# A change to a kernel

A Trainium2 kernel in raw Bass. Each change is traced through the code before it is run; then its result is given, and at the end why.

## The inputs

From the reference program:

~~~python
kernel_name = 'mk_flamingo_gated_d2_seqx_r4_9b6004'
~~~

The reference program's inputs, by name, type and shape:

~~~text
x: float32 [8, 256, 512]
ctx_2048: float32 [8, 256, 512]
g_xattn: float32 [2]
g_ffn: float32 [2]
L0_xattn_q_w: float32 [512, 512]
L0_xattn_q_b: float32 [512]
L0_xattn_k_w: float32 [512, 512]
L0_xattn_k_b: float32 [512]
L0_xattn_v_w: float32 [512, 512]
L0_xattn_v_b: float32 [512]
L0_xattn_k_img_w: float32 [512, 512]
L0_xattn_k_img_b: float32 [512]
L0_xattn_v_img_w: float32 [512, 512]
L0_xattn_v_img_b: float32 [512]
L0_xattn_o_w: float32 [512, 512]
L0_xattn_o_b: float32 [512]
L0_xattn_norm_q_w: float32 [512]
L0_xattn_norm_k_w: float32 [512]
L0_xattn_norm_k_img_w: float32 [512]
L0_ffn_w_gate: float32 [2048, 512]
L0_ffn_w_up: float32 [2048, 512]
L0_ffn_w_down: float32 [512, 2048]
L0_ffn_ln_weight: float32 [2048]
L1_xattn_Wq: float32 [512, 2048]
L1_xattn_Wk: float32 [512, 2048]
L1_xattn_Wv: float32 [512, 2048]
L1_xattn_Wo: float32 [2048, 512]
L1_ffn_ln1_w: float32 [512]
L1_ffn_ln2_w: float32 [512]
L1_ffn_kv_d_w: float32 [512, 128]
L1_ffn_q_d_w: float32 [512, 128]
L1_ffn_k_u_w: float32 [128, 256]
L1_ffn_v_u_w: float32 [128, 512]
L1_ffn_q_u_w: float32 [128, 256]
L1_ffn_rope_k_w: float32 [512, 256]
L1_ffn_rope_q_w: float32 [128, 256]
L1_ffn_o_w: float32 [512, 512]
L1_ffn_sh_gate: float32 [512, 256]
L1_ffn_sh_up: float32 [512, 256]
L1_ffn_sh_down: float32 [256, 512]
L1_ffn_r_gate: float32 [7, 512, 256]
L1_ffn_r_up: float32 [7, 512, 256]
L1_ffn_r_down: float32 [7, 256, 512]
L1_ffn_router_w: float32 [512, 7]
L1_ffn_router_b: float32 [7]
~~~

## The kernel

This version passes the check below. Parts that the changes do not touch are left out, as marked.

~~~python
from contextlib import ExitStack
import numpy as np
import concourse.bass as bass
from concourse import mybir
ALU = mybir.AluOpType
ACT = mybir.ActivationFunctionType
AX = mybir.AxisListType
F32 = mybir.dt.float32
F32R = mybir.dt.float32r
BF16 = mybir.dt.bfloat16
I32 = mybir.dt.int32
U32 = mybir.dt.uint32
P = 128
BATCH, SEQ, D = 8, 256, 512
TOK = BATCH * SEQ
TILES = TOK // P
TB = SEQ // P
C = D // P
NH = 16
ROUND = 12582912.0
# ... lines 21 to 30 left out
def wait_apart(eng, sem, value, begun):
    eng.wait_ge(sem, value)
    eng.wait_ge(begun, 1)
class Chain:
    def __init__(self, eng, sem, begun):
        self.eng, self.sem, self.begun, self.base, self.n = eng, sem, begun, 0, 0
    def turn(self, base):
        self.base, self.n = base, 0
    def step(self, ins):
        ins.then_inc(self.sem, 1)
        self.n += 1
    def wait(self):
        self.eng.wait_ge(self.sem, self.base + self.n)
def inverse_sqrt(dve, chain, out, var, tmp):
    chain.step(dve.tensor_scalar(out.bitcast(I32), var.bitcast(I32), -0.5, 1597463007.0, ALU.mult, ALU.add))
    for _ in range(3):
        chain.wait()
        chain.step(dve.tensor_tensor(tmp, out, out, ALU.mult))
        chain.wait()
        chain.step(dve.scalar_tensor_tensor(tmp, tmp, -0.5, var, ALU.mult, ALU.mult))
        chain.wait()
        chain.step(dve.scalar_tensor_tensor(out, tmp, 1.5, out, ALU.add, ALU.mult))
INVERSE_SQRT_STEPS = 10
class Norm:
    def __init__(self, nc, tag, x, begun, place, stats=None):
        self.x, self.begun, self.given = x, begun, stats is not None
        self.agg, self.var, self.rstd, self.tmp = (
            place(nc.sbuf_tensor(f"{tag}_ln_{n}", [P, TILES, *shape], F32))
            for n, shape in (("agg", (2,)), ("var", ()), ("rstd", ()), ("tmp", ())))
        self.stats = stats if self.given else place(nc.sbuf_tensor(f"{tag}_ln_stats", [P, TILES, 6], F32))
        self.stats_done, self.steps = nc.alloc_semaphore(f"{tag}_ln_stats_done"), nc.alloc_semaphore(f"{tag}_ln_steps")
    def find_spread(self, dve, chain, first, end):
        part = slice(first, end)
        if not self.given:
            with dve.Fori(first, end) as n:
                dve.bn_stats(self.stats[:, bass.ds(n, 1), :].rearrange("p o n -> p (o n)"), tile_of(self.x, n)).then_inc(self.stats_done, 1)
            dve.wait_ge(self.stats_done, end)
        for n in range(first, end):
            ins = dve.bn_aggr(self.agg[:, n, :], self.stats[:, n, :])
        chain.step(ins)
        chain.wait()
        chain.step(dve.tensor_scalar(self.var[:, part], self.agg[:, part, 1], LN_EPS, None, ALU.add))
        chain.wait()
        inverse_sqrt(dve, chain, self.rstd[:, part], self.var[:, part], self.tmp[:, part])
        chain.wait()
    def normalised(self, dve, out, n):
        return dve.tensor_scalar(out, tile_of(self.x, n), self.agg[:, bass.ds(n, 1), 0:1].rearrange("p o e -> p (o e)"),
                                 self.rstd[:, bass.ds(n, 1)], ALU.subtract, ALU.mult)
class Picks:
    def __init__(self, nc, ctx):
        def sb(name, shape, dt=F32):
            return ctx.enter_context(nc.sbuf_tensor(f"picks_{name}", shape, dt, side="right"))
# ... lines 83 to 92 stand in the diff
    return x[:, bass.ds(n, 1), :].rearrange("p o n -> p (o n)")
def chunks(bank):
    return bank.rearrange("p (c q) -> p c q", c=C)
class Attention:
    def __init__(self, nc, ctx, tag, begun, ident, units, scale, turned_buffers, causal=False):
        self.begun, self.ident, self.units, self.scale, self.buffers = begun, ident[:, :], units, scale, turned_buffers
        self.groups = units // TB
        self.causal = causal
        def sb(name, shape, dt=F32):
            return ctx.enter_context(nc.sbuf_tensor(f"{tag}_{name}", shape, dt))
        self.prob = sb("prob", [P, 2, 4, SEQ])
        self.prob_t = sb("prob_t", [P, turned_buffers, TB, 4, SEQ])
        self.peak, self.neg_peak, self.mass, self.inv_mass = (sb(n, [P, 2, 4]) for n in ("peak", "neg_peak", "mass", "inv_mass"))
        self.s_ps = ctx.enter_context(nc.psum_tensor(f"{tag}_s_ps", [P, 4, SEQ], F32))
        self.t_ps = ctx.enter_context(nc.psum_tensor(f"{tag}_t_ps", [P, TB, 512], F32))
        self.o_ps = ctx.enter_context(nc.psum_tensor(f"{tag}_o_ps", [P, 2, 512], F32))
        def sem(name):
            return nc.alloc_semaphore(f"{tag}_{name}")
        self.s_ready, self.peak_found, self.peak_done, self.exp_done = sem("s_ready"), sem("peak_found"), sem("peak_done"), sem("exp_done")
        self.mass_inverted, self.prob_done, self.t_ready = sem("mass_inverted"), sem("prob_done"), sem("t_ready")
        self.turned0, self.turned1 = sem("turned0"), sem("turned1")
        self.o_ready, self.o_hi_done, self.o_lo_done = sem("o_ready"), sem("o_hi_done"), sem("o_lo_done")
# ... lines 115 to 129 left out
    def find_peak(self, dve, b, u, scale=None):
        n, w = b * self.units + u, self.keys(u)
        for half in range(2):
# ... lines 133 to 135 left out
            dve.tensor_reduce(peak, self.s_ps[:, js, 0:w], AX.X, ALU.max).then_inc(self.peak_found, 1)
            dve.wait_ge(self.peak_found, 2 * n + (half + 1))
            if scale is None:
                ins = dve.tensor_scalar(neg_peak, peak, -self.scale, None, ALU.mult)
            else:
                ins = dve.tensor_scalar(neg_peak, peak, scale, -1.0, ALU.mult, ALU.mult)
            ins.then_inc(self.peak_done, 1)
    def exponentials(self, act, b, u, scale=None):
        n, w = b * self.units + u, self.keys(u)
        act.wait_ge(self.t_ready, at(b, TB * self.units, TB * (u - 1)))
        for j in range(4):
            if j % 2 == 0:
                act.wait_ge(self.peak_done, 2 * n + (j // 2 + 1))
            ins = act.activation(self.prob[:, u % 2, j, 0:w], self.s_ps[:, j, 0:w], ACT.Exp, bias=self.neg_peak[:, u % 2, j:j + 1],
                                 scale=self.scale if scale is None else scale, accum_out=self.mass[:, u % 2, j:j + 1])
            if j % 2 == 1:
                ins.then_inc(self.exp_done, 1)
    def invert_mass(self, dve, b, u):
        n = b * self.units + u
        for half in range(2):
            js = slice(2 * half, 2 * half + 2)
            dve.wait_ge(self.exp_done, 2 * n + (half + 1))
            dve.reciprocal(self.inv_mass[:, u % 2, js], self.mass[:, u % 2, js]).then_inc(self.mass_inverted, 1)
# ... lines 159 to 202 left out
    def output_low(self, dve, b, g, to, high, of):
        dve.wait_ge(self.o_hi_done, b * self.groups + g + 1)
        dve.tensor_tensor(to, of, f32(high), ALU.subtract).then_inc(self.o_lo_done, 1)
def image_attention(nc, x_res, ident, begun, x_dram, ctx_t, w_t, rows, gate, handed, picks):
# ... lines 207 to 209 left out
    QB, KB, VB, OB, NQ, NK = range(6)
# ... lines 211 to 218 left out
    with ExitStack() as ctx:
        def sb(name, shape, dt=F32):
            return ctx.enter_context(nc.sbuf_tensor(f"{tag}_{name}", shape, dt))
        def sem(name):
            return nc.alloc_semaphore(f"{tag}_{name}")
# ... lines 224 to 230 left out
        gate_sb, gain = sb("gate_sb", [P, 1]), sb("gain", [P, 1])
        ctx_f = sb("ctx_f", [P, C, SEQ])
        ctx_hi, ctx_lo = sb("ctx_hi", [P, C, SEQ], F32R), sb("ctx_lo", [P, C, SEQ], F32R)
        xt_hi, xt_lo = sb("xt_hi", [P, C, SEQ], F32R), sb("xt_lo", [P, C, SEQ], F32R)
        xn, qf, kf = sb("xn", [P, TB, D]), sb("qf", [P, TB, D]), sb("kf", [P, TB, D])
        qt_hi, qt_lo = sb("qt_hi", [P, C, SEQ], F32R), sb("qt_lo", [P, C, SEQ], F32R)
# ... lines 237 to 243 stand in the diff
        eps = sb("eps", [P, TB])
        neg_peak = sb("neg_peak", [P, TB, P])
        peak_t = sb("peak_t", [P, SEQ], F32R)
        pick_f = early_raw[:, 0, 0:2, :].rearrange("p a (b n) -> p (a b) n", b=2)
        stats, agg = sb("stats", [P, TB, 6]), sb("agg", [P, TB, 2])
# ... lines 249 to 252 left out
        raw_v = early_raw[:, :, :, :].rearrange("p a j s -> p (a j s)").rearrange("p (c n) -> p c n", c=C)
        raw = prob[:, :, :, :, :].rearrange("p a j t s -> p a (j t s)").rearrange("p a (c n) -> p a c n", c=C)
        s_ps = ctx.enter_context(nc.psum_tensor(f"{tag}_s_ps", [P, 4, TB, SEQ], F32))
# ... lines 256 to 264 left out
        row_done, gain_done, eps_done = sem("row_done"), sem("gain_done"), sem("eps_done")
# ... lines 266 to 268 left out
        xn_done, xt_hi_done, k_hat_done, q_hat_done = sem("xn_done"), sem("xt_hi_done"), sem("k_hat_done"), sem("q_hat_done")
        kt_hi_done, qt_hi_done, k_squared, q_squared = sem("kt_hi_done"), sem("qt_hi_done"), sem("k_squared"), sem("q_squared")
        s_ready, peak_done, st_ready, exp_done = sem("s_ready"), sem("peak_done"), sem("st_ready"), sem("exp_done")
        mass_half, w_ready = sem("mass_half"), sem("w_ready")
# ... lines 273 to 278 stand in the diff
        TURNS = range(-2, BATCH)
        FIRST_PLACES = (("q0", 1), ("q1", 1), ("v0", 1), ("v1", 1))
        PLACES = (("mt", 0), ("xt0", 1), ("v0", 1), ("xt1", 1), ("mean", -1), ("q0", 1), ("q1", 1), ("m0", 0), ("v1", 1), ("kt0", 1),
                  ("kt1", 1), ("n0", 0), ("qt0", 1), ("qt1", 1), ("m1", 0), ("k0", 2), ("n1", 0), ("k1", 2), ("o0", 0), ("o1", 0))
        use_of = {("xt0", 0): 0, ("xt1", 0): 1}
# ... lines 284 to 308 left out
        def await_ready(eng, name, s):
            eng.wait_ge(ring_ready, use_of[name, s] + 1)
# ... lines 311 to 313 left out
        def _(sp):
# ... lines 315 to 322 left out
            sp.dma_start(gate_sb[:, :], gate).then_inc(gate_in, 16)
# ... lines 324 to 331 left out
            def load_piece(k):
# ... lines 333 to 339 left out
                sp.dma_start(piece(k), handed.w_dram[n // PER_WEIGHT][:, cols]).then_inc(piece_in[r], 16)
# ... lines 341 to 375 left out
        def _(pool):
            def context_low(s):
# ... lines 378 to 380 left out
                pool.tensor_tensor(ctx_lo[:, :, :], ctx_f[:, :, :], f32(ctx_hi[:, :, :]), ALU.subtract).then_inc(ctx_lo_done, 1)
            def add_row(s):
                pool.wait_ge(xn_done, TB * s + TB)
                for t in range(TB):
                    ins = pool.tensor_tensor(x_res[:, s * TB + t, :], x_res[:, s * TB + t, :], row[:, OB, :], ALU.add)
                ins.then_inc(row_added, 1)
            def output_low(i, h):
                pool.wait_ge(o_hi_done, 2 * i + h + 1)
                pool.tensor_tensor(o_lo[:, 2 * h:2 * h + 2, :], o_f[:, :, :], f32(o_hi[:, 2 * h:2 * h + 2, :]),
                                   ALU.subtract).then_inc(o_lo_done, 1)
# ... lines 391 to 393 left out
            pool.memset(shifts[:, 1:2], -ROUND).then_inc(consts_done, 1)
# ... lines 395 to 405 left out
            for r in range(2):
# ... lines 407 to 410 left out
                ins = pool.memset(share[:, r, 1 - r:2 - r], 0.0)
            ins.then_inc(spread_done, 1)
            context_low(0)
            pool.wait_ge(w_hi_done[WV], 1)
            pool.tensor_tensor(w_lo[WV][:, :, :], raw_v, f32(w_hi[WV][:, :, :]), ALU.subtract).then_inc(w_lo_done[WV], 1)
# ... lines 416 to 624 left out
        def _(act):
# ... lines 626 to 684 left out
            def next_weights(i, place):
                for k in steps_of(i, place):
# ... lines 687 to 692 left out
                    else:
# ... lines 694 to 697 left out
                        act.activation(of, of, ACT.Identity, bias=shifts[:, 0:1], scale=inv_mean[:, w:w + 1]).then_inc(shifted, 1)
                        act.wait_ge(shifted, n + 1)
                        act.activation(of.bitcast(BF16)[:, 0:PIECE], of, ACT.Sign, bias=shifts[:, 1:2]).then_inc(rounded, 1)
# ... lines 701 to 710 left out
            act.activation(gain[:, :], gate_sb[:, :], ACT.Tanh).then_inc(gain_done, 1)
            for i in TURNS:
# ... lines 713 to 753 left out
                if now:
                    output_raw(i, 1)
                next_weights(i, 3)
# ... lines 757 to 765 stand in the diff
            def find_spread(s):
                kx_chain.turn((CHAIN + 2) * s)
                if here(s):
                    kx_chain.step(spread(s))
            def spread(s):
                dve.wait_ge(x_in[s - 4] if s >= 4 else (x_in0, x_in1, x_rest)[min(s, 2)], 16)
                for t in range(TB):
                    dve.bn_stats(stats[:, t, :], x_res[:, s * TB + t, :]).then_inc(stats_done, 1)
                dve.wait_ge(stats_done, TB * s + TB)
                for t in range(TB):
                    ins = dve.bn_aggr(agg[:, t, :], stats[:, t, :])
                return ins
            def normalise(s):
                if s > 0:
                    await_ready(dve, "xt1", s - 1)
                for t in range(TB):
                    dve.tensor_scalar(xn[:, t, :], x_res[:, s * TB + t, :], agg[:, t, 0:1], kx_rstd[:, TB + t:TB + t + 1],
                                      ALU.subtract, ALU.mult).then_inc(xn_done, 1)
            def key_scales(s):
                if here(s + 1):
                    kx_chain.wait()
                    dve.tensor_scalar(kx_var[:, TB:], agg[:, :, 1], LN_EPS, None, ALU.add)
                if s >= 0:
                    dve.wait_ge(k_squared, TB * s + TB)
                    ins = dve.scalar_tensor_tensor(kx_var[:, 0:TB], k_sum[:, :], 1.0 / D, eps[:, :], ALU.mult, ALU.add)
                else:
                    ins = dve.memset(kx_var[:, 0:TB], 1.0)
                kx_chain.step(ins)
                kx_chain.wait()
                inverse_sqrt(dve, kx_chain, kx_rstd[:, :], kx_var[:, :], kx_tmp[:, :])
                kx_chain.wait()
# ... lines 797 to 800 left out
            def query_scales(s):
                dve.wait_ge(q_squared, TB * s + TB)
                q_chain.turn(CHAIN * s + s)
                q_chain.step(dve.scalar_tensor_tensor(q_var[:, :], q_sum[:, :], 1.0 / D, eps[:, :], ALU.mult, ALU.add))
                q_chain.wait()
                inverse_sqrt(dve, q_chain, q_rstd[:, :], q_var[:, :], q_tmp[:, :])
                q_chain.wait()
# ... lines 808 to 819 left out
            def low(name, s, t, to, high, done):
                dve.wait_ge(done, TB * s + t + 1)
                cols = slice(t * P, (t + 1) * P)
                dve.tensor_tensor(to[:, :, cols], chunks(bank_of(f"{name}{t}", s)), f32(high[:, :, cols]),
                                  ALU.subtract).then_inc(free_of(f"{name}{t}", s), 1)
            def find_peak(s, c):
# ... lines 826 to 828 left out
                dve.tensor_reduce(neg_peak[:, :, c::HD].rearrange("p t j -> p j t"), s_ps[:, :, :, :], AX.X, ALU.max,
                                  negate=True).then_inc(peak_done, 1)
            def invert(i, h):
# ... lines 832 to 834 left out
                dve.reciprocal(inv_mass[:, :], bank_of(f"m{h}", i)[:, 0:SEQ]).then_inc(free_of(f"m{h}", i), 1)
# ... lines 836 to 840 left out
            def add_to_x(i, t):
                await_ready(dve, f"o{t}", i)
                dve.wait_ge(row_added, i + 1)
                x = x_res[:, i * TB + t, :]
                dve.scalar_tensor_tensor(x, bank_of(f"o{t}", i), gain[:, 0:1], x, ALU.mult, ALU.add).then_inc(free_of(f"o{t}", i), 1)
# ... lines 846 to 852 stand in the diff
                                  ALU.add).then_inc(free_of("mean", 0), 1)
                await_free(dve, "mean", 0)
                dve.tensor_scalar(handed.w_mean[:, :], total[:, :], 1.0 / (D * 2048), 1e-5, ALU.mult, ALU.max).then_inc(mean_steps, 2)
                dve.wait_ge(mean_steps, 2)
                dve.reciprocal(inv_mean[:, :], handed.w_mean[:, :]).then_inc(mean_steps, 1)
            dve.wait_ge(eps_done, 1)
            find_spread(0)
# ... lines 860 to 868 left out
            for i in TURNS:
                now, nxt, after = here(i), here(i + 1), here(i + 2)
                if i == -1:
                    dve.wait_ge(row_done, 1)
                if i >= 0 and nxt:
# ... lines 874 to 879 stand in the diff
                if i == 1:
                    mean_magnitudes()
                if nxt:
                    find_spread(i + 2)
# ... lines 884 to 892 left out
                if i == -1:
                    value(i + 1, 0)
                    dve.wait_ge(gain_done, 1)
                    dve.tensor_scalar(row[:, OB, :], row[:, OB, :], gain[:, 0:1], None, ALU.mult).then_inc(row_done, 1)
# ... lines 897 to 932 left out
def quantised_ffn(nc, x_res, ident, begun, handed, ln_row, gate, cross, cross_w):
# ... lines 934 to 937 left out
    with ExitStack() as ctx:
        def sb(name, shape, dt=F32):
            return ctx.enter_context(nc.sbuf_tensor(f"b_{name}", shape, dt))
# ... lines 941 to 952 stand in the diff
        junk = sb("junk", [P, 512], BF16)
        x_peak, x_scale = sb("x_peak", [P, TB]), sb("x_scale", [P, TB])
        up_scale, gate_scale = sb("up_scale", [P, 2, TB]), sb("gate_scale", [P, 2, TB])
# ... lines 956 to 963 left out
        d_ps = ctx.enter_context(nc.psum_tensor("b_d_ps", [P, 512], F32))
        gate_in, lnw_in, gain_done, ident_done = sem("gate_in"), sem("lnw_in"), sem("gain_done"), sem("ident_done")
        cross_in, cross_hi_done, cross_stats = sem("cross_in"), sem("cross_hi_done"), sem("cross_stats")
        steps, spread_found, centred, xn_done, spread_x, xq_done, xt_ready, xqt_done = (
            sem(n) for n in ("steps", "spread_found", "centred", "xn_done", "spread_x", "xq_done", "xt_ready", "xqt_done"))
        g_ready, u_ready, sg_done, h_done, hw_done, squared = (sem(n) for n in ("g_ready", "u_ready", "sg_done", "h_done", "hw_done", "squared"))
        spread_h, hq_done, ht_ready, ht_copied, d_ready, x_done, scales_done, down_done = (
            sem(n) for n in ("spread_h", "hq_done", "ht_ready", "ht_copied", "d_ready", "x_done", "scales_done", "down_done"))
# ... lines 972 to 980 left out
        def _(sp):
            sp.dma_start(gate_sb[:, :], gate).then_inc(gate_in, 16)
# ... lines 983 to 987 left out
        def _(pool):
            def weight(n, k):
                pool.wait_ge(h_done, n * NB + k + 1)
                if k == 0 and n >= 2:
                    pool.wait_ge(hq_done, n - 1)
# ... lines 993 to 999 stand in the diff
                for t in range(TB):
                    n = j * TB + t
                    pool.wait_ge(centred, n - 1)
                    pool.tensor_tensor(xn[:, t, :], xc[:, t, :], norm_of.rstd[:, n:n + 1].to_broadcast([P, D]), ALU.mult).then_inc(xn_done, 1)
# ... lines 1004 to 1011 left out
                    normalise((n + 3) // 2)
            pool.wait_ge(cross_hi_done, 1)
            pool.tensor_tensor(cross.wq_lo[:, :, :], cross.raw[:, 0], f32(cross.wq_hi[:, :, :]), ALU.subtract)
# ... lines 1015 to 1022 stand in the diff
                mm.then_inc(xt_ready, 1)
            def up(n, k):
                if k == 0:
                    pe.wait_ge(xqt_done, n // 2 + 1)
                m = n * NB + k
                for ps, w, free, ready in ((g_ps, w_gate, sg_done, g_ready), (u_ps, w_up, h_done, u_ready)):
                    if m >= 2:
                        pe.wait_ge(free, m - 1)
                    for c in range(C):
                        mm = pe.matmul(ps[:, k % 2, :], xqt[:, n // 2 % 2, c, n % 2, :], w[:, c, quarter(k)], start=c == 0, stop=c == C - 1)
# ... lines 1033 to 1058 left out
                    up(n, 2)
                    up(n, 3)
                if tile(n - 2):
                    down(n - 2)
# ... lines 1063 to 1069 stand in the diff
                act.wait_ge(xt_ready, j + 1)
                if j >= 2:
                    act.wait_ge(u_ready, 2 * (j - 1) * NB)
                act.activation(xqt[:, j % 2], xt_ps[:, :, :, :], ACT.Copy).then_inc(xqt_done, 1)
            def silu(n, k):
                m = n * NB + k
                if k == 0:
                    act.wait_ge(scales_done, n // 2 + 1)
# ... lines 1078 to 1080 left out
                act.activation(sg[:, k % 2, :], g_ps[:, k % 2, :], ACT.Silu, scale=gate_scale[:, n // 2 % 2, n % 2:n % 2 + 1]).then_inc(sg_done, 1)
# ... lines 1082 to 1087 left out
            def round_h(n):
# ... lines 1089 to 1091 left out
                act.activation(hq[:, n % 2, :], hw[:, n % 2, :], ACT.Copy, bias=-ROUND).then_inc(hq_done, 1)
            def copy_h(n, half):
                act.wait_ge(ht_ready, 2 * n + half + 1)
                if half == 0 and n > 0:
                    act.wait_ge(d_ready, n)
# ... lines 1097 to 1104 stand in the diff
                    silu(n, 1)
                    square(n, 0)
                if tile(n - 2):
                    copy_h(n - 2, 0)
# ... lines 1109 to 1119 left out
                if n % 2 == 0 and tile(n + 2):
                    round_x((n + 2) // 2)
                if n == TILES:
                    act.wait_ge(cross_in, 32)
                    act.activation(cross.wq_hi[:, :, :], cross.raw[:, 0], ACT.Copy).then_inc(cross_hi_done, 1)
        @block.vector
# ... lines 1126 to 1132 stand in the diff
                chain.wait()
                chain.step(dve.reciprocal(x_scale[:, :], x_peak[:, :]))
                dve.tensor_scalar(up_scale[:, j % 2, :], x_peak[:, :], w_mean[:, 1:2], None, ALU.mult)
                dve.tensor_scalar(gate_scale[:, j % 2, :], x_peak[:, :], w_mean[:, 0:1], None, ALU.mult).then_inc(scales_done, 1)
            def spread_x_out(j):
                chain.wait()
                for t in range(TB):
                    dve.tensor_scalar(xn[:, t, :], xn[:, t, :], x_scale[:, t:t + 1], ROUND, ALU.mult, ALU.add).then_inc(spread_x, 1)
            def gated(n, k):
                m = n * NB + k
                if k == 0:
                    dve.wait_ge(scales_done, n // 2 + 1)
# ... lines 1145 to 1149 left out
                dve.scalar_tensor_tensor(h[:, n % 2, quarter(k)], u_ps[:, k % 2, :], up_scale[:, n // 2 % 2, n % 2:n % 2 + 1], sg[:, k % 2, :],
                                         ALU.mult, ALU.mult).then_inc(h_done, 1)
            def find_peak(n, half):
                dve.wait_ge(hw_done, n * NB + 2 * half + 2)
                chain.step(dve.tensor_reduce(h_peak[:, n % 2, half:half + 1], hw[:, n % 2, half * F // 2:(half + 1) * F // 2], AX.X, ALU.max,
                                             apply_absolute_value=True))
            def invert_deviation(n):
                one = slice(n % 2, n % 2 + 1)
                rstd, tmp, half = h_rstd[:, one], h_tmp[:, one], h_half[:, one]
                dve.wait_ge(squared, n * NB + NB)
                chain.step(dve.tensor_reduce(sq_all[:, one], sq_sum[:, n % 2, :], AX.X, ALU.add))
                chain.wait()
                dve.tensor_reduce(h_all[:, one], h_peak[:, n % 2, :], AX.X, ALU.max)
                chain.step(dve.tensor_scalar(h_var[:, one], sq_all[:, one], 1.0 / F, RMS_EPS, ALU.mult, ALU.add))
                chain.wait()
                dve.tensor_scalar(half, h_var[:, one], -0.5, None, ALU.mult)
                chain.step(dve.tensor_scalar(rstd.bitcast(I32), h_var[:, one].bitcast(I32), -0.5, 1597463007.0, ALU.mult, ALU.add))
                for _ in range(3):
                    chain.wait()
                    chain.step(dve.scalar_tensor_tensor(tmp, rstd, half, rstd, ALU.mult, ALU.mult))
                    chain.wait()
                    chain.step(dve.scalar_tensor_tensor(rstd, tmp, 1.5, rstd, ALU.add, ALU.mult))
            def find_scales(n):
                one = slice(n % 2, n % 2 + 1)
                chain.wait()
                chain.step(dve.tensor_scalar(h_all[:, one], h_all[:, one], h_rstd[:, one], 1e-5, ALU.mult, ALU.max))
                chain.wait()
                chain.step(dve.reciprocal(h_scale[:, one], h_all[:, one]))
                dve.tensor_scalar(down_scale[:, n % 4:n % 4 + 1], h_all[:, one], down_gain[:, 0:1], None, ALU.mult).then_inc(down_done, 1)
                chain.wait()
                chain.step(dve.tensor_scalar(h_scale[:, one], h_scale[:, one], h_rstd[:, one], 127.0, ALU.mult, ALU.mult))
            def spread_out(n):
                chain.wait()
                dve.tensor_scalar(hw[:, n % 2, :], hw[:, n % 2, :], h_scale[:, n % 2:n % 2 + 1], ROUND, ALU.mult, ALU.add).then_inc(spread_h, 1)
            def add_to_x(n):
                dve.wait_ge(d_ready, n + 1)
                dve.wait_ge(down_done, n + 1)
# ... lines 1187 to 1200 stand in the diff
                if tile(n - 1):
                    find_scales(n - 1)
                if tile(n):
# ... lines 1204 to 1208 left out
                if n % 2 == 0 and tile(n + 2):
                    find_x_scales((n + 2) // 2)
                if tile(n):
                    gated(n, 2)
                if n % 2 == 0 and tile(n + 2):
                    spread_x_out((n + 2) // 2)
# ... lines 1215 to 1222 left out
                if n == TILES + 1:
                    dve.wait_ge(cross_stats, 2 * TB)
                    cross.find_spread(dve, chain, 0, 2 * TB)
                    cross.normalise(dve, x_res, 0)
LATENT_PARTS = (2 * C * P, 3 * (D // 2) + D)
class CrossHanded:
    def __init__(self, nc, ctx):
        def sb(name, shape, dt=F32):
            return ctx.enter_context(nc.sbuf_tensor(f"bc_{name}", shape, dt, side="right"))
        lat, up = LATENT_PARTS
        words = 2 * C * D + TB * D
        sb("early", [P, words])
        base = self.base = nc.sbuf_top
        def place(name, shape, dt, word):
            return nc.alloc_sbuf_tensor_at(f"bc_{name}", shape, dt, offset=base + 4 * word)
        self.raw, self.xn = place("raw", [P, 2, C, D], F32, 0), place("xn", [P, TB, D], F32, 2 * C * D)
        latent = place("latent", [P, 2 * lat + 2 * up], F32R, 0)
        self.latent_hi, self.latent_lo = [latent[:, 0:lat], latent[:, 2 * lat:2 * lat + up]], [latent[:, lat:2 * lat], latent[:, 2 * lat + up:]]
        self.ln = place("ln", [P, D], F32, words - D)
        self.wq_hi, self.wq_lo = sb("wq_hi", [P, C, D], F32R), sb("wq_lo", [P, C, D], F32R)
        self.late_hi, self.late_lo = (w[:, :, :].rearrange("p c n -> p (c n)") for w in (self.wq_hi, self.wq_lo))
        self.xt_hi, self.xt_lo = sb("xt_hi", [P, C, SEQ], F32R), sb("xt_lo", [P, C, SEQ], F32R)
        self.lat_hi, self.lat_lo = sb("lat_hi", [P, 2, SEQ], F32R), sb("lat_lo", [P, 2, SEQ], F32R)
        self.row_var, self.row_rstd, self.row_tmp = (sb(n, [P, 2, TILES]) for n in ("row_var", "row_rstd", "row_tmp"))
        self.shift, self.ratio = sb("shift", [P, TILES]), sb("ratio", [P, TILES])
        self.stats, self.agg = sb("stats", [P, TILES, 6]), sb("agg", [P, TILES, 2])
        self.var, self.rstd, self.tmp = (sb(n, [P, TILES]) for n in ("var", "rstd", "tmp"))
    def tile_stats(self, dve, x_res, n):
        return dve.bn_stats(self.stats[:, n, :], x_res[:, n, :])
    def find_spread(self, dve, chain, first, end):
        part = slice(first, end)
        for n in range(first, end):
            ins = dve.bn_aggr(self.agg[:, n, :], self.stats[:, n, :])
        chain.step(ins)
        chain.wait()
        chain.step(dve.tensor_scalar(self.var[:, part], self.agg[:, part, 1], LN_EPS, None, ALU.add))
        chain.wait()
        inverse_sqrt(dve, chain, self.rstd[:, part], self.var[:, part], self.tmp[:, part])
        chain.wait()
    def find_row_scales(self, dve, chain, first, end):
        part = slice(first, end)
        for n in range(first, end):
            ins = dve.bn_aggr(self.agg[:, n, :], self.stats[:, n, :])
        chain.step(ins)
        chain.wait()
        dve.tensor_scalar(self.row_var[:, 0, part], self.agg[:, part, 1], LN_EPS, None, ALU.add)
        chain.step(dve.tensor_scalar(self.row_var[:, 1, part], self.agg[:, part, 1], 1.0 + LN_EPS, LN_EPS * LN_EPS, ALU.mult, ALU.add))
        chain.wait()
        rstd = self.row_rstd[:, :, part]
        inverse_sqrt(dve, chain, rstd, self.row_var[:, :, part], self.row_tmp[:, :, part])
        chain.wait()
        dve.scalar_tensor_tensor(self.shift[:, part], self.agg[:, part, 0], -1.0, rstd[:, 0, :], ALU.mult, ALU.mult)
        chain.step(dve.tensor_tensor(self.ratio[:, part], rstd[:, 0, :], rstd[:, 1, :], ALU.mult))
        chain.wait()
        return dve.tensor_tensor(self.ratio[:, part], self.ratio[:, part], self.row_var[:, 0, part], ALU.mult)
    def normalise(self, dve, x_res, s):
        for t in range(TB):
            n = s * TB + t
            ins = dve.tensor_scalar(self.xn[:, t, :], x_res[:, n, :], self.agg[:, n, 0:1], self.rstd[:, n:n + 1], ALU.subtract, ALU.mult)
        return ins
def cross_attention(nc, x_res, ident, begun, handed, xnt_dram, ctx_t, w_t, gate, latent_w, latent_ln):
# ... lines 1284 to 1291 left out
    with ExitStack() as ctx:
        def sb(name, shape, dt=F32):
            return ctx.enter_context(nc.sbuf_tensor(f"c_{name}", shape, dt))
        def sem(name):
            return nc.alloc_semaphore(f"c_{name}")
        raw, xn = handed.raw, handed.xn
        w_hi = [handed.wq_hi] + [sb(f"w_hi{n}", [P, C, D], F32R) for n in (WK, WV, WO)]
        w_lo = [handed.wq_lo] + [sb(f"w_lo{n}", [P, C, D], F32R) for n in (WK, WV, WO)]
        gate_sb, gain = sb("gate_sb", [P, 1]), sb("gain", [P, 1])
# ... lines 1301 to 1312 left out
        gate_in, gain_done, w_in, w_hi_done, w_lo_done = sem("gate_in"), sem("gain_done"), [sem("w_in0"), sem("w_in1")], sem("w_hi_done"), sem("w_lo_done")
        xt_in, ctx_in, xt_hi_done, xt_lo_done, stored = (sem(n) for n in ("xt_in", "ctx_in", "xt_hi_done", "xt_lo_done", "stored"))
        ctx_hi_done, ctx_lo_done, ring_ready, ring_free = sem("ctx_hi_done"), sem("ctx_lo_done"), sem("ring_ready"), [sem("ring_free0"), sem("ring_free1")]
        xn_done, stats_done, chain_steps = sem("xn_done"), sem("stats_done"), sem("chain_steps")
        latent_in, ln_in, rope_in, latent_hi_done, latent_lo_done, rope_hi_done = (
            sem(n) for n in ("latent_in", "ln_in", "rope_in", "latent_hi_done", "latent_lo_done", "rope_hi_done"))
        scales_done, rows_done, scaled, turned_hi_done, lat_hi_done = (
            sem(n) for n in ("scales_done", "rows_done", "scaled", "turned_hi_done", "lat_hi_done"))
# ... lines 1321 to 1336 left out
        def await_ready(eng, name, s):
            eng.wait_ge(ring_ready, use_of[name, s] + 1)
# ... lines 1339 to 1344 left out
        def _(sp):
# ... lines 1346 to 1350 left out
            def store_turned(s):
                await_free(sp, "xt0", s)
                await_free(sp, "xt1", s)
# ... lines 1354 to 1620 left out
        def _(dve):
# ... lines 1622 to 1648 left out
            for s in TURNS:
# ... lines 1650 to 1713 left out
                if s == LATENT + 5:
                    dve.wait_ge(ln_in, 16)
                    for t in range(TB):
                        dve.wait_ge(rows_done, t + 1)
                        ins = dve.scalar_tensor_tensor(rows[:, t, :], rows[:, t, :], handed.ratio[:, t:t + 1], handed.ln[:, :], ALU.mult, ALU.mult)
# ... lines 1719 to 1726 left out
class ExpertHanded:
    def __init__(self, nc, ctx, late_base, expert_words):
        def sb(name, shape, dt=F32):
            return ctx.enter_context(nc.sbuf_tensor(f"el_{name}", shape, dt))
        self.router = sb("router", [P, C, 8])
        self.ln = sb("ln", [P, D])
        self.var, self.rstd, self.tmp = (sb(n, [P, TILES]) for n in ("var", "rstd", "tmp"))
        self.gate, self.bias, self.gain = sb("gate", [P, 8]), sb("bias", [P, 8]), sb("gain", [P, 8])
        base = nc.sbuf_base + 4 * TB * D
        self.w_hi = nc.alloc_sbuf_tensor_at("el_w_hi", [P, expert_words], F32R, offset=base)
        self.raw = nc.alloc_sbuf_tensor_at("el_raw", [P, expert_words], F32, offset=base + 4 * expert_words)
        self.w_lo = nc.alloc_sbuf_tensor_at("el_w_lo", [P, expert_words], F32R, offset=late_base)
        self.r = nc.alloc_sbuf_tensor_at("el_r", [P, 2, TB, D], F32, offset=late_base + 4 * expert_words)
# ... lines 1740 to 1745 left out
    def normalise(self, dve, h_res, b):
        for t in range(TB):
            n = b * TB + t
            ins = dve.scalar_tensor_tensor(self.r[:, b % 2, t, :], h_res[:, n, :], self.rstd[:, n:n + 1], self.ln[:, :], ALU.mult, ALU.mult)
        return ins
def latent_attention(nc, x_res, h_res, h_sq, ident, begun, handed, picks, w_dram, rope_dram, late, expert_dram, expert_rows):
# ... lines 1752 to 1763 left out
    with ExitStack() as ctx:
        def sb(name, shape, dt=F32):
            return ctx.enter_context(nc.sbuf_tensor(f"d_{name}", shape, dt))
        def sem(name):
            return nc.alloc_semaphore(f"d_{name}")
# ... lines 1769 to 1789 left out
        s_ps = ctx.enter_context(nc.psum_tensor("d_s_ps", [P, 4, 512], F32))
# ... lines 1791 to 1806 left out
        stats_done, steps, scales_done, y_done, a_done = (sem(n) for n in ("stats_done", "steps", "scales_done", "y_done", "a_done"))
# ... lines 1808 to 1814 left out
        gain_done = sem("gain_done")
# ... lines 1816 to 1833 left out
        def await_ready(eng, name, s):
            eng.wait_ge(ring_ready, use_of[name, s] + 1)
# ... lines 1836 to 1856 left out
        def _(pool):
# ... lines 1858 to 1884 left out
            def cut(i, c):
                n = C * i + c
                pool.wait_ge(exp_done, 2 * n + 2)
                for t in range(TB):
                    block = prob[:, n % PROBS, :, t * SEQ:t * SEQ + P]
                    ins = pool.affine_select(out=block, in_=block, compare_op=ALU.is_ge, fill=0.0, base=0,
# ... lines 1891 to 2382 left out
def expert_ffn(nc, x_res, h_res, h_sq, ident, begun, early, w_dram, out, rows_dram):
    ROUTED = w_dram.shape[0] - 1
    I = w_dram.shape[2] // (3 * C)
# ... lines 2386 to 2400 left out
    with ExitStack() as ctx:
        def sb(name, shape, dt=F32):
            return ctx.enter_context(nc.sbuf_tensor(f"e_{name}", shape, dt))
        def at_top(name, shape, dt=F32):
            return ctx.enter_context(nc.sbuf_tensor(f"e_{name}", shape, dt, side="right"))
        def sem(name):
            return nc.alloc_semaphore(f"e_{name}")
# ... lines 2408 to 2417 left out
        gain = early.gain
# ... lines 2419 to 2429 left out
        g_ps, u_ps, d_ps, t_ps = (ctx.enter_context(nc.psum_tensor(f"e_{n}_ps", [P, 2, 512], F32)) for n in ("g", "u", "d", "t"))
# ... lines 2431 to 2441 left out
        before, ones, row_no = (raw[:, 1, k * P:(k + 1) * P] for k in range(2, 5))
# ... lines 2443 to 2452 left out
        steps, r_done, t_ready, rt_hi_done, rt_done = (sem(n) for n in ("steps", "r_done", "t_ready", "rt_hi_done", "rt_done"))
# ... lines 2454 to 2760 left out
        def _(dve):
            chain = Chain(dve, steps, begun)
            def norm(b):
# ... lines 2764 to 2779 left out
            def step(ins):
                chain.step(ins)
                chain.wait()
# ... lines 2783 to 2863 left out
            def up_low(s):
                hi, lo = (far_hi, far_lo) if s % 2 else (w_hi[:, :], w_lo[:, :])
                dve.wait_ge(up_hi_done, s)
                dve.tensor_tensor(lo[:, 0:UP], landing(s)[:, 0:UP], f32(hi[:, 0:UP]), ALU.subtract).then_inc(up_lo_done, 1)
            def down_low(s):
                hi, lo = (far_hi, far_lo) if s % 2 else (w_hi[:, :], w_lo[:, :])
                dve.wait_ge(down_hi_done, s)
                dve.tensor_tensor(lo[:, UP:], landing(s)[:, UP:], f32(hi[:, UP:]), ALU.subtract).then_inc(down_lo_done, 1)
            def add_h(n):
                dve.scalar_tensor_tensor(x_res[:, n, :], h_res[:, n, :], gain[:, 0:1], x_res[:, n, :], ALU.mult, ALU.add).then_inc(h_added, 1)
# ... lines 2874 to 2881 left out
            def low(n):
                dve.wait_ge(hi_done, n + 1)
                dve.tensor_tensor(act_lo[:, n % 2, :, :].rearrange("p k q -> p (k q)"), act_f[:, :],
                                  f32(act_hi[:, n % 2, :, :]).rearrange("p k q -> p (k q)"), ALU.subtract).then_inc(lo_done, 1)
            def take(n):
# ... lines 2887 to 2898 left out
                else:
                    if n == BATCH - 1:
                        dve.wait_ge(h_added, TB)
                    for t in range(TB):
                        x = x_res[:, n * TB + t, :]
                        ins = dve.scalar_tensor_tensor(x, d_ps[:, t, :], gain[:, 0:1], x, ALU.mult, ALU.add)
                    ins.then_inc(d_free, 1)
            def rows_low(n):
                j = n - FIRST
                for t in range(TB):
# ... lines 2909 to 2912 left out
                    dve.tensor_tensor(xt_lo[:, j % 2, :, here], chunks(t_ps[:, t, :]), f32(xt_hi[:, j % 2, :, here]),
                                      ALU.subtract).then_inc(xt_lo_done, 1)
            dve.memset(prob[:, :, :], -1.0)
            early.find_rstd(dve, chain, h_sq, TILES - TB, TILES)
            for b in range(BATCH):
                split_low(b)
                if b == 0:
                    dve.wait_ge(router_hi_done, 1)
                    dve.tensor_tensor(router_lo, router_raw, f32(router_hi), ALU.subtract).then_inc(router_done, 1)
# ... lines 2922 to 2928 left out
            dve.tensor_tensor(w_lo[:, UP:], early.raw[:, UP:], f32(w_hi[:, UP:]), ALU.subtract).then_inc(shared_lo_done, 1)
# ... lines 2930 to 2957 left out
def decoder(nc, a, out):
    with ExitStack() as ctx:
        x_res = ctx.enter_context(nc.sbuf_tensor("x_res", [P, TILES, D], F32))
        ident = ctx.enter_context(nc.sbuf_tensor("ident", [P, P], F32))
        begun = ctx.enter_context(nc.semaphore("begun"))
        blank = ctx.enter_context(nc.semaphore("blank"))
        with nc.Block() as block:
            @block.gpsimd
            def _(pool):
                pool.memset(ident[:, :], 0.0).then_inc(blank, 1)
                pool.wait_ge(blank, 1)
                pool.affine_select(out=ident[:, :], in_=ident[:, :], compare_op=ALU.not_equal, fill=1.0, base=0,
                                   pattern=[[-1, P]], channel_multiplier=1).then_inc(begun, 1)
        xnt_dram = nc.dram_tensor("xnt_scratch", (BATCH, P, C, SEQ), F32, kind="Internal").ap()
# ... lines 2972 to 2978 stand in the diff
                with nc.cleanup_on_exit():
                    quantised_ffn(nc, x_res, ident, begun, handed, a["b_ln"], a["g_ffn0"], cross, a["c_w"])
            with nc.cleanup_on_exit():
                cross_attention(nc, x_res, ident, begun, cross, xnt_dram, a["ctx_t"], a["c_w"], a["g_xattn1"], a["d_w"], a["d_ln"])
            h_res = ctx.enter_context(nc.sbuf_tensor("h_res", [P, TILES, D], F32))
            h_sq = ctx.enter_context(nc.sbuf_tensor("h_sq", [P, TILES], F32))
            late = ExpertHanded(nc, ctx, cross.base, a["e_w"].shape[2])
            with nc.cleanup_on_exit():
                latent_attention(nc, x_res, h_res, h_sq, ident, begun, cross, picks, a["d_w"], a["rope"], late, a["e_w"][0],
                                 (a["e_ln"], a["router"], a["g_ffn1"], a["router_b"]))
        rows_dram = nc.dram_tensor("rows_scratch", (TOK, D), F32, kind="Internal").ap()
        with nc.cleanup_on_exit():
            expert_ffn(nc, x_res, h_res, h_sq, ident, begun, late, a["e_w"], out, rows_dram)
# ... lines 2992 to 3004 left out
def layouts(i):
# ... lines 3006 to 3010 left out
    a["b_w"] = np.stack([rows_on_partitions(i[f"L0_ffn_w_{n}"].T).reshape(P, -1) for n in ("gate", "up", "down")])
# ... lines 3012 to 3038 left out
~~~

## The check

Each version is built for the chip and then run in the instruction-level simulator with its race detector on. The run must end, and the outputs must be finite and agree with the reference within bounds. A version can fail by a data race, a semaphore race, a deadlock, NaN or inf, wrong values, a read of memory that it has not written, or a refusal by the build. The simulator fills memory that was never written with NaN and refuses most reads of bytes that still belong to an earlier tile.

## Change 1, to the kernel above

~~~diff
--- before.py
+++ after.py
@@ -83,10 +83,13 @@
         self.pick, self.share, self.spread = sb("pick", [P, C, P], F32R), sb("share", [P, 2, D // NH]), sb("spread", [P, 2, P])
 PER_WEIGHT = 8
 class Handed:
-    def __init__(self, nc, ctx, w_dram):
+    def __init__(self, nc, ctx, w_dram, x_res, begun):
         self.wq = ctx.enter_context(nc.sbuf_tensor("ab_wq", [P, 3 * 2 * C * D], F32R))
         self.w_mean = ctx.enter_context(nc.sbuf_tensor("ab_w_mean", [P, 3], F32))
         self.stats = ctx.enter_context(nc.sbuf_tensor("ab_stats", [P, TILES, 6], F32))
+        self.norm = Norm(nc, "b", x_res, begun, ctx.enter_context, self.stats)
+        self.xq = ctx.enter_context(nc.sbuf_tensor("ab_xq", [P, TB, D], BF16))
+        self.x_peak, self.x_scale = (ctx.enter_context(nc.sbuf_tensor(f"ab_{n}", [P, TB], F32)) for n in ("x_peak", "x_scale"))
         self.w_dram = w_dram
         self.wq_dram = nc.dram_tensor("wq_scratch", (3, P, PER_WEIGHT * 1024), BF16, kind="Internal").ap()
 def tile_of(x, n):
@@ -237,7 +240,7 @@
         kt_hi, kt_lo = sb("kt_hi", [P, C, SEQ], F32R), sb("kt_lo", [P, C, SEQ], F32R)
         v = sb("v", [P, 2, TB, D])
         prob = sb("prob", [P, 2, 4, TB, SEQ])
-        early_raw = sb("early_raw", [P, 2, 4, SEQ])
+        early_raw = nc.alloc_sbuf_tensor_at("a_early_raw", [P, 2, 4, SEQ], F32, offset=nc.sbuf_base)
         o_hi, o_lo = sb("o_hi", [P, C, SEQ], F32R), sb("o_lo", [P, C, SEQ], F32R)
         o_f, inv_mass = sb("o_f", [P, 2, SEQ]), sb("inv_mass", [P, SEQ])
         pick, share, spread_f = picks.pick, picks.share, picks.spread
@@ -273,6 +276,7 @@
         o_raw_done, o_hi_done, o_lo_done = sem("o_raw_done"), sem("o_hi_done"), sem("o_lo_done")
         row_added, x_done, kx_steps, q_steps, stats_done = (
             sem("row_added"), sem("x_done"), sem("kx_steps"), sem("q_steps"), sem("stats_done"))
+        next_steps, next_spread, next_stats = sem("next_steps"), sem("next_spread"), sem("next_stats")
         block = ctx.enter_context(nc.Block())
         def here(s):
             return 0 <= s < BATCH
@@ -757,9 +761,12 @@
                 if now:
                     output_high(i, 1)
                 next_weights(i, 4)
+                if i == BATCH - 1:
+                    act.wait_ge(next_spread, TB)
+                    act.activation(handed.xq[:, :, :], xn[:, :, :], ACT.Copy, bias=-ROUND)
         @block.vector
         def _(dve):
-            kx_chain, q_chain = Chain(dve, kx_steps, begun), Chain(dve, q_steps, begun)
+            kx_chain, q_chain, next_chain = Chain(dve, kx_steps, begun), Chain(dve, q_steps, begun), Chain(dve, next_steps, begun)
             def weights_low(n, of):
                 dve.wait_ge(w_hi_done[n], 1)
                 dve.tensor_tensor(w_lo[n][:, :, :], of, f32(w_hi[n][:, :, :]), ALU.subtract).then_inc(w_lo_done[n], 1)
@@ -846,7 +853,24 @@
             def find_spread_after(i):
                 await_free(dve, "o1", i)
                 for t in range(TB):
-                    dve.bn_stats(handed.stats[:, i * TB + t, :], x_res[:, i * TB + t, :])
+                    dve.bn_stats(handed.stats[:, i * TB + t, :], x_res[:, i * TB + t, :]).then_inc(next_stats, 1)
+            def quantise_first():
+                norm = handed.norm
+                dve.wait_ge(next_stats, TILES - TB)
+                norm.find_spread(dve, next_chain, 0, TILES - TB)
+                await_ready(dve, "xt1", BATCH - 1)
+                for t in range(TB):
+                    ins = dve.tensor_scalar(xn[:, t, :], x_res[:, t, :], norm.agg[:, t, 0:1], norm.rstd[:, t:t + 1], ALU.subtract, ALU.mult)
+                next_chain.step(ins)
+                next_chain.wait()
+                next_chain.step(dve.tensor_reduce(handed.x_peak[:, :], xn[:, :, :], AX.X, ALU.max, apply_absolute_value=True))
+                next_chain.wait()
+                next_chain.step(dve.tensor_scalar(handed.x_peak[:, :], handed.x_peak[:, :], 1e-5, 1.0 / 127.0, ALU.max, ALU.mult))
+                next_chain.wait()
+                next_chain.step(dve.reciprocal(handed.x_scale[:, :], handed.x_peak[:, :]))
+                next_chain.wait()
+                for t in range(TB):
+                    dve.tensor_scalar(xn[:, t, :], xn[:, t, :], handed.x_scale[:, t:t + 1], ROUND, ALU.mult, ALU.add).then_inc(next_spread, 1)
             def mean_magnitudes():
                 await_ready(dve, "mean", 0)
                 dve.tensor_reduce(total[:, :], bank_of("mean", 0)[:, 0:PIECES].rearrange("p (w k) -> p w k", w=3), AX.X,
@@ -874,6 +898,8 @@
                     low("xt", i + 1, 0, xt_lo, xt_hi, xt_hi_done)
                 if i >= 1:
                     find_spread_after(i - 1)
+                if i == BATCH - 1:
+                    quantise_first()
                 if i >= 0 and nxt:
                     value(i + 1, 0)
                     low("xt", i + 1, 1, xt_lo, xt_hi, xt_hi_done)
@@ -941,12 +967,12 @@
         def sem(name):
             return nc.alloc_semaphore(f"b_{name}")
         w_mean = handed.w_mean
-        gate_sb, gain, down_gain = sb("gate_sb", [P, 1]), sb("gain", [P, 1]), sb("down_gain", [P, 1])
+        gate_sb, gain, down_gain, warm = (sb(n, [P, 1]) for n in ("gate_sb", "gain", "down_gain", "warm"))
         lnw = sb("lnw", [P, F])
         ident_b = sb("ident_b", [P, P], BF16)
-        norm_of = Norm(nc, "b", x_res, begun, ctx.enter_context, handed.stats)
+        norm_of = handed.norm
         xn, xc = sb("xn", [P, TB, D]), sb("xc", [P, TB, D])
-        xq, xqt = sb("xq", [P, TB, D], BF16), sb("xqt", [P, 2, C, TB, P], BF16)
+        xq, xqt = handed.xq, sb("xqt", [P, 2, C, TB, P], BF16)
         sg = sb("sg", [P, 2, 512])
         h, hw, hq = sb("h", [P, 2, F]), sb("hw", [P, 2, F]), sb("hq", [P, 2, F], BF16)
         hqt = sb("hqt", [P, FC, P], BF16)
@@ -993,7 +1019,8 @@
                 cols = quarter(k)
                 pool.tensor_tensor(hw[:, n % 2, cols], h[:, n % 2, cols], lnw[:, cols], ALU.mult).then_inc(hw_done, 1)
             def normalise(j):
-                pool.wait_ge(xq_done, j)
+                if j > 1:
+                    pool.wait_ge(xq_done, j - 1)
                 for t in range(TB):
                     n = j * TB + t
                     pool.tensor_tensor(xc[:, t, :], x_res[:, n, :], norm_of.agg[:, n, 0:1].to_broadcast([P, D]), ALU.subtract).then_inc(centred, 1)
@@ -1015,8 +1042,9 @@
         @block.tensor
         def _(pe):
             def turn_x(j):
-                pe.wait_ge(xq_done, j + 1)
-                pe.wait_ge(xqt_done, j)
+                if j > 0:
+                    pe.wait_ge(xq_done, j)
+                    pe.wait_ge(xqt_done, j)
                 for t in range(TB):
                     for c in range(C):
                         mm = pe.transpose(xt_ps[:, c, t, :], xq[:, t, c * P:(c + 1) * P], ident_b[:, :])
@@ -1063,7 +1091,7 @@
         @block.scalar
         def _(act):
             def round_x(j):
-                act.wait_ge(spread_x, j * TB + TB)
+                act.wait_ge(spread_x, j * TB)
                 act.wait_ge(xt_ready, j)
                 act.activation(xq[:, :, :], xn[:, :, :], ACT.Copy, bias=-ROUND).then_inc(xq_done, 1)
             def copy_x(j):
@@ -1097,8 +1125,8 @@
                 act.activation(hqt[:, half * FC // 2:(half + 1) * FC // 2, :], ht_ps[:, half], ACT.Copy).then_inc(ht_copied, 1)
             act.wait_ge(gate_in, 16)
             act.activation(gain[:, :], gate_sb[:, :], ACT.Tanh).then_inc(gain_done, 1)
-            round_x(0)
             copy_x(0)
+            act.activation(warm[:, :], gain[:, :], ACT.Silu)
             for n in range(PERIODS):
                 if tile(n):
                     silu(n, 0)
@@ -1126,7 +1154,7 @@
         def _(dve):
             chain = Chain(dve, steps, begun)
             def find_x_scales(j):
-                dve.wait_ge(xn_done, j * TB + TB)
+                dve.wait_ge(xn_done, j * TB)
                 chain.step(dve.tensor_reduce(x_peak[:, :], xn[:, :, :], AX.X, ALU.max, apply_absolute_value=True))
                 chain.wait()
                 chain.step(dve.tensor_scalar(x_peak[:, :], x_peak[:, :], 1e-5, 1.0 / 127.0, ALU.max, ALU.mult))
@@ -1187,14 +1215,11 @@
                 x = x_res[:, n, :]
                 dve.scalar_tensor_tensor(x, d_ps[:, :], down_scale[:, n % 4:n % 4 + 1], x, ALU.mult, ALU.add).then_inc(x_done, 1)
             dve.tensor_copy(ident_b[:, :], ident[:, :]).then_inc(ident_done, 1)
-            norm_of.find_spread(dve, Chain(dve, norm_of.steps, begun), 0, TILES)
-            for t in range(TB):
-                ins = dve.tensor_scalar(xn[:, t, :], x_res[:, t, :], norm_of.agg[:, t, 0:1], norm_of.rstd[:, t:t + 1], ALU.subtract, ALU.mult)
-                ins.then_inc(xn_done, 1)
+            dve.tensor_scalar(up_scale[:, 0, :], handed.x_peak[:, :], w_mean[:, 1:2], None, ALU.mult)
+            dve.tensor_scalar(gate_scale[:, 0, :], handed.x_peak[:, :], w_mean[:, 0:1], None, ALU.mult).then_inc(scales_done, 1)
+            norm_of.find_spread(dve, Chain(dve, norm_of.steps, begun), TILES - TB, TILES)
             dve.wait_ge(gain_done, 1)
             dve.tensor_scalar(down_gain[:, :], w_mean[:, 2:3], gain[:, 0:1], 1.0 / 127.0, ALU.mult, ALU.mult).then_inc(spread_found, 1)
-            find_x_scales(0)
-            spread_x_out(0)
             for n in range(PERIODS):
                 if tile(n):
                     gated(n, 0)
@@ -2972,7 +2997,7 @@
         with ExitStack() as bc:
             picks = Picks(nc, bc)
             with ExitStack() as ab:
-                handed = Handed(nc, ab, a["b_w"])
+                handed = Handed(nc, ab, a["b_w"], x_res, begun)
                 with nc.cleanup_on_exit():
                     image_attention(nc, x_res, ident, begun, a["x"], a["ctx_t"], a["a_w"], a["a_rows"], a["g_xattn0"], handed, picks)
                 cross = CrossHanded(nc, bc)
~~~

### Trace

1. The diff, hunk by hunk.
 - `Handed` gains `norm` (agg, var, rstd, tmp, two semaphores), `xq`, `x_peak`, `x_scale`.
 - `early_raw` becomes a tensor placed at `nc.sbuf_base`.
 - Semaphores `next_steps`, `next_spread`, `next_stats` are added.
 - ACT, turn 7: waits `next_spread`, writes `handed.xq` from `xn`.
 - DVE: `next_chain`; the `bn_stats` increment `next_stats`; `quantise_first` is called at turn 7.
 - FFN: `warm`, `norm_of`, `xq` come from new places.
 - Pool `normalise`, PE `turn_x`, ACT `round_x` and DVE `find_x_scales` get shifted counts.
 - ACT drops `round_x(0)` and adds a Silu on `warm`.
 - The DVE prologue takes its first scales from `handed.x_peak` and finds spread for tiles 14 and 15 only.
 - The constructor call gets two more arguments.

2. Space. The image block loses 8192 B for `early_raw`. `Handed` gains 16*5*4 = 320 B, 2048 B for `xq` and 16 B of peaks. That block shrinks. The FFN moves the same buffers and adds `warm` plus duplicated `x_peak` and `x_scale`, about 20 B. The full FFN total cannot be formed from the printed lines, and the growth is negligible.

3. What lies under `early_raw` now? The placement reserves nothing, so the next allocations, `o_hi` and `o_lo` (each 4*256*4 = 4096 B), cover exactly its 8192 B. Its printed uses are `raw_v` and `pick_f`. Pool reads `raw_v` and increments `w_lo_done[WV]`; DVE and ACT splits have their own semaphores. The first `o_hi` write needs an attention output of turn 0, which needs V, which needs both halves of WV. That dependence puts the write after the reads. `pick_f` is a startup source for `pick`, which attention also consumes. The waits on PE and lines 249 to 252 are left out, so this closes on data flow only, without an exact line.

4. `next_stats`. `TILES` = 16, `TB` = 2. `find_spread_after(i - 1)` runs from i = 1: 2 increments there, 8 by i = 4, and at i = 7 `find_spread_after(6)` makes 14. `quantise_first` follows and waits for `TILES - TB` = 14. All 14 are DVE's own earlier increments; the last two come later on the same queue. No other increment can meet the wait.

5. `quantise_first` itself. `find_spread(dve, next_chain, 0, 14)` waits after the last `bn_aggr`, after the variance and within the inverse square root, 12 steps in all, and ends with `chain.wait()`. So `agg` and `rstd` have landed before they serve as scalars. `x_res` tiles 0 and 1 were last written in turn 0, and `await_free(dve, "o1", i)` has since covered them. Is `xn` free? `await_ready(dve, "xt1", BATCH - 1)` waits for PE's last transpose of the block-7 rows; `xt0` is earlier in `PLACES`. That transpose belongs to turn 6, so it needs nothing later from DVE. Peak, clamp, reciprocal and spreading are each separated by `next_chain.wait()`. Operands match the FFN forms: [P, 2, 512] reduced to [P, 2] in SBUF.

6. The ACT end of it. `act.wait_ge(next_spread, TB)` needs 2, and two spreading instructions give 2. ACT stands at the end of turn 7, after `output_high(i, 1)`, so Pool and PE are not starved of `o_hi`. No cycle. The copy carries no increment; PE reads `xq` in the following block. Another hand-over has this form: Pool writes `cross.wq_lo` last in the FFN with no increment, for use in the next block. That shows the block exit is relied on for completion, and this access rests on it.

7. FFN counts. DVE no longer produces two `xn_done`. For j = 1 Pool gives 1 and 2, and `find_x_scales(1)` waits 2; j = 4 waits 8; j = 7 waits 14, all matching. `scales_done` is 1 after the two prologue products, then 2 after `find_x_scales(1)`. `spread_x_out(1)` raises `spread_x` to 2, and `round_x(1)` waits 2 together with `xt_ready` 1, so PE has read the handed `xq`. That gives `xq_done` 1, which `turn_x(1)` waits for with `xqt_done` 1. Pool `normalise(2)` waits `xq_done` 1, the read of the previous `xn`; `normalise(1)` overwrites nobody's data now. For j = 7 the count is 6, from `round_x(1)` to `round_x(6)`. The removed waits all have their removed producers.

8. Does `turn_x(0)` still wait for `ident_b`? `ident_done` exists and is incremented by DVE, but PE's prologue is left out. Nothing printed decides it.

9. `norm_of.steps` was never incremented in the image block, since `next_chain` uses `next_steps`. A fresh Chain on it starts at 0 correctly. Tiles 14 and 15 finish before `spread_found`. The two Norm semaphores now live outside `cleanup_on_exit`, so they may stay nonzero at the end, with no later wait on them in this run.

10. The warming instruction and its neighbours on ACT:
 `act.activation(gain[:, :], gate_sb[:, :], ACT.Tanh).then_inc(gain_done, 1)`
 `copy_x(0)`
 `act.activation(warm[:, :], gain[:, :], ACT.Silu)`
 Silu reads `gain`, which Tanh writes on the same engine. Is there a wait that proves Tanh complete? `gain_done` is waited on by DVE, not by ACT. `copy_x(0)` waits `xt_ready` >= 1, raised by PE's `turn_x(0)`, which for j = 0 now waits for neither `xq_done` nor `xqt_done`. By the printed lines PE's chain does not come back from Tanh.

11. Does queue order suffice? The Trainium skill, in its VectorE page's DRAIN note, says a same-engine read-after-write is not made safe by the drain, and reports the stale read also for a ScalarE accumulator used by the next op. It also says that on DVE one intervening op removed the staleness; here the `xqt` copy intervenes. That concerns measured timing, not an ordering edge. The kernel elsewhere puts a wait between such pairs, as ACT does with `act.wait_ge(shifted, n + 1)`. The write of `gain` and its read by Silu thus have no semaphore between them. `warm` is never read, so no wrong value can follow; only the race detector can object.

12. Weighing. Counts, aliasing and the turn-7 quantisation hold in the printed lines. The one unclosed access is ACT's read of `gain` after its own Tanh with no wait on `gain_done`. It is present on every schedule. If the detector requires completion edges within an engine, it is reported early in the FFN block; if it accepts the intervening instruction, the version should pass. The forecast leans to a data race, with a pass the close alternative.

Verdict before the run: it fails with a data race (chance of passing: 42 in 100).

### Result

The version failed with a data race.

~~~text
RaceCondition: Single-core race (core 0)
READ(b_gain) without proper synchronization with prior op WRITE(b_gain) which is Activation instruction #272, but this READ is only synchronized with Activation instructions through #271.
Prior Instruction I-7473 : ACT Activation wait:S[b_gate_in]>=16 out=[dt.float32@b_gain_set:[[1, 128], [1, 1]]] in=[dt.float32@b_gate_sb_set:[[1, 128], [1, 1]], 0, 1, 0] func=ActivationFunctionType.Tanh  update:S[b_gain_done]++1
Current Instruction I-7476 : ACT Activation out=[dt.float32@b_warm_set:[[1, 128], [1, 1]]] in=[dt.float32@b_gain_set:[[1, 128], [1, 1]], 0, 1, 0] func=ActivationFunctionType.Silu 
~~~

## Trying a fix

Steps 10 and 11 found this fault. The message's write #272 is the `Tanh` into `b_gain`, and its read is the `Silu` that change 1 added, synchronised only through #271. The repair supplies ACT's own wait on `gain_done` before that read.

~~~diff
--- before.py
+++ after.py
@@ -1127,4 +1127,5 @@
             act.activation(gain[:, :], gate_sb[:, :], ACT.Tanh).then_inc(gain_done, 1)
             copy_x(0)
+            act.wait_ge(gain_done, 1)
             act.activation(warm[:, :], gain[:, :], ACT.Silu)
             for n in range(PERIODS):
~~~

The `Tanh` raises `gain_done` to 1 when its write is complete, and ACT issued it before the wait, so the read is ordered and no cycle arises. No other count or allocation changes. What remains is a fault later in the FFN that this one hid, such as a shifted count beside left-out lines, or the two `Norm` semaphores outside the cleanup. The printed counts agree, which favours a pass. Chance of passing: 85 in 100.

The patched version passed the check.

The run confirms that the wait on `gain_done` orders the Silu after the Tanh, and that no later fault that the check can find was hidden behind the first; the patched version was not run on a chip. The patch cures the fault and keeps the whole change, warming Silu included. It gives up only the freedom of ACT to start that Silu before the Tanh has completed. No other printed line needs the same mend.

## Why change 1 failed

Off PE, a read after a write on one engine inside one block needs a wait that covers the writer or an explicit drain; the message shows that queue order with a copy in between does not count. The Trainium skill, on its VectorE page, reports that AWS's compiler likewise treats a same-engine read after a write as needing a semaphore. Before the change no printed ACT line read `gain`, and DVE waited on `gain_done`. A chip would take no wrong value from this pair, since nothing reads `warm`.

The trace in hindsight. The trace's verdict was right, and so was the forecast of the try. Step 10 decided it, with the missing wait on ACT. Step 12 left open whether the intervening `xqt` copy would satisfy the detector; the message settles that it does not. Recounted: 12 chain steps, 14 `next_stats` increments, `xn_done` 14 and `xq_done` 6 at j = 7 all hold. Step 3 closed on data flow with the PE waits left out, step 6 argued by likeness to `cross.wq_lo`, and step 8 could not be decided from print. The patched version passes with those parts unchanged, so the check raises no objection to them.

To carry over. When a change adds an instruction, such as a warming activation, that reads a value the same engine has just produced, look before it for a wait that covers the producer, on the producer's own semaphore or on one whose increment is ordered after the producer's completion; a copy between them, or a wait on another engine that never awaited the producer, is not enough for the checker, even if the result is discarded.
